# A change to a kernel

A Trainium2 kernel in Tile. Each change is traced through the code before it is run; then its result is given, and at the end why.

## The inputs

From the reference program:

~~~python
kernel_name = 'mk_adaln_ffn_d2_seqx_r4_59dd1c'
~~~

The reference program's inputs, by name, type and shape:

~~~text
x: float32 [8, 256, 512]
itok_Bx257_0_4111: int32 [8, 257]
itok_B_37_3939: int32 [8]
itok_B_0_6: int32 [8]
L0_cond_Wq: float32 [512, 512]
L0_cond_Wk: float32 [256, 512]
L0_cond_Wv: float32 [256, 512]
L0_cond_Wo: float32 [512, 512]
L0_cond_q_norm_scale: float32 [64]
L0_cond_k_norm_scale: float32 [64]
L0_cond_k_blocks: float32 [4112, 4, 16, 64]
L0_cond_v_blocks: float32 [4112, 4, 16, 64]
L0_ffn_gate_w: float32 [8, 512]
L0_ffn_W: float32 [512, 512]
L0_ffn_atoms: float32 [64, 4096]
L0_ffn_expert_atom_weights: float32 [8, 64]
L0_ffn_importance: float32 [8, 4096]
L0_ffn_mask_idx: int32 [4096]
L1_cond_W: float32 [512, 512]
L1_cond_A: float32 [8, 16, 512]
L1_cond_Bm: float32 [8, 512, 16]
L1_cond_scalings: float32 [8]
L1_ffn_gate_w: float32 [512, 8]
L1_ffn_fc1_w: float32 [8, 512, 512]
L1_ffn_fc1_b: float32 [8, 512]
L1_ffn_fc2_w: float32 [8, 512, 512]
L1_ffn_fc2_b: float32 [8, 512]
L1_ffn_alpha: float32 [8]
~~~

## The kernel

This version passes the check below. Parts that the changes do not touch are left out, as marked.

~~~python
from contextlib import ExitStack
import concourse.bass as bass
import concourse.tile as tile
from concourse import mybir
from concourse.masks import make_identity
from concourse._compat import with_exitstack
F32 = mybir.dt.float32
I32 = mybir.dt.int32
AF = mybir.ActivationFunctionType
ALU = mybir.AluOpType
AX = mybir.AxisListType
PSUM = bass.MemoryType.PSUM
DRAM = bass.MemoryType.DRAM
P = 128
B, T, D = 8, 256, 512
N = B * T
NT = N // P
NTB = N // 512
KC = D // P
H, G, HD = 8, 4, 64
HALF = HD // 2
# ... lines 22 to 25 left out
E = 8
HR = P // 2
# ... lines 28 to 30 left out
NSQ = NSC // 4
# ... lines 32 to 41 left out
class Plan:
    PAIRED, FULL = 128 * HR, 256 * HR
    def __init__(self, full, side, tiles):
        self.full = list(range(E)) + [e for e in range(E) for _ in range(full[e] - 1)]
        self.side = [e for e in range(E) for _ in range(side[e])]
        self.tiles = tiles
        self.F, self.D = len(self.full), len(self.side)
        self.n = self.F + self.D
        self.by_expert = []
        for e in range(E):
            t = P + HR * side[e]
            u = t + P * (full[e] - 1)
            early = self.FULL + P * e
            second = self.PAIRED + HR * (self.F + sum(side[:e])) - P
            whole = self.FULL + P * (E + sum(full[:e]) - e) - t
            first = HR * self.F - u
            self.by_expert.append((t, u, early + 1, second - early, whole - second, first - whole))
# ... lines 59 to 61 left out
def two_layer_kernel(ctx: ExitStack, tc: tile.TileContext, io: dict, out: bass.AP):
    nc = tc.nc
    ctx.enter_context(nc.allow_non_contiguous_dma(reason="small index, scale and bias loads"))
    const = ctx.enter_context(tc.tile_pool(name="const", bufs=1))
    dram = ctx.enter_context(tc.tile_pool(name="dram", bufs=1, space=DRAM))
    kv_new = dram.tile([N, 2 * G * HD], F32, name="kv_new")
# ... lines 68 to 71 left out
    ident = const.tile([P, P], F32, name="ident")
    make_identity(nc, ident)
    lg0 = const.tile([P, NT, E], F32, name="lg0")
    RK, BW = 16, 32
    aTg = const.tile([P, KC, B, BW], F32, name="aTg")
    GB = const.tile([P, B // 4, D], F32, name="GB")
    def in_a_row(products, late=False):
        for j, product in enumerate(products):
            if j == 0:
                first = product()
                if late:
                    tc.keep_in_program_order(first)
# ... lines 84 to 100 stand in the diff
        for d in range(KC):
            nc.tensor.transpose(pt[:, d, :], parts[:, d * P : (d + 1) * P], ident)
        nc.vector.tensor_reduce(
            dst,
            pt.rearrange("p d (o c) -> p d c o", o=KC)[:, :, :E, :],
            AX.X,
            ALU.add,
        )
    def routing_constants(pool, plan=None, late=False, quads=False):
        after = tc.keep_in_program_order if late else lambda ins: ins
# ... lines 111 to 139 left out
        if plan:
            fixed_i = pool.tile([P, 6, E], I32, name="fixed_i")
            for j, values in enumerate(zip(*plan.by_expert)):
# ... lines 143 to 174 left out
        part = pool.tile([P, 1], F32, name="part")
        after(nc.vector.tensor_copy(part, part_i))
# ... lines 177 to 180 left out
        return earlier, ahead, same_e, below_e, count, tok, part, fixed, ones
    def ranks(*args):
        return finished(ranks_in_parts(*args))
    def ranks_in_parts(pool, psum, consts, sel, tags=("route_a", "route_b")):
# ... lines 185 to 188 left out
        pst = psum.tile([n, P], F32, name="pst", tag=tags[0])
        nc.tensor.transpose(pst, flat_sel, ident)
# ... lines 191 to 226 left out
        at = pool.tile(each, F32, name="at")
# ... lines 228 to 252 left out
    def fill_slots(keep, pool, psum, tag, consts, slot, rem, cf, n, at_once, quads, ways=1, hots=None):
        count, tok, part = consts[4:7]
# ... lines 255 to 264 left out
        wide = P // ways if ways > 1 else 2 * n
# ... lines 266 to 326 left out
        if ways > 1:
            parts = pool.tile([P, P], F32, name="parts")
# ... lines 329 to 349 left out
    def route_early(keep, pool, psum, consts, sel, coef, tag, hots):
# ... lines 351 to 353 left out
        _, prk = yield from ranks_in_parts(pool, psum, consts, sel, ("misc", "misc"))
# ... lines 355 to 374 left out
        slot = pool.tile([P, 2 * nt], F32, name="slot")
# ... lines 376 to 381 left out
    def route(keep, pool, psum, consts, plan, sel, coef, tag, beside=None, skip=0, quads=False):
# ... lines 383 to 431 left out
        slot = pool.tile(both, F32, name="slot")
# ... lines 433 to 450 left out
        filled = finished(
# ... lines 452 to 474 left out
        at = pool.tile(each, F32, name="at")
# ... lines 476 to 511 left out
        slot = pool.tile([P, 2 * NT], F32, name="slot")
# ... lines 513 to 542 left out
    def shifted_exp(pool, val, ex):
        each = list(val.shape)
        mx = pool.tile(each[:2], F32, name="mx")
# ... lines 546 to 550 left out
    def normalized(pool, val):
        each = list(val.shape)
        sm = pool.tile(each[:2], F32, name="sm")
# ... lines 554 to 578 left out
    def columns(lists, s):
        first, have = [(f, have) for f, have in lists if f <= s][-1]
# ... lines 581 to 592 left out
    def multiplied(py, xT, weights, experts):
# ... lines 594 to 603 left out
        in_a_row(
# ... lines 605 to 614 left out
    def transposed(dst, src):
        for k in range(KC):
            nc.tensor.transpose(dst[:, k, :], src[:, k * P : (k + 1) * P], ident)
    def turned(pool, psum, xs, copy=nc.vector.tensor_copy):
        pa = psum.tile([P, KC, P], F32, name="pa")
        transposed(pa, xs)
        xsT = pool.tile([P, KC, P], F32, name="xsT")
        copy(xsT, pa)
# ... lines 623 to 640 left out
    op = ost.enter_context(tc.tile_pool(name="op", bufs=1, side="right"))
    woT = op.tile([P, KC, D], F32, name="woT")
    gwo = op.tile([P, KC, BW], F32, name="gwo")
    nc.gpsimd.memset(gwo, 0.0)
    oTs = {}
    def load_delta(half, pool, engines, bufs, tag="raw", paced=False, cuts=1):
        dsrc = delta_d[: D * D, :].rearrange("(c p r) e -> c p r e", p=P, r=D)
        QD = D // 4
        places = [(k, slice(j * QD, (j + 1) * QD)) for k in range(HK) for j in range(4)]
        raws = []
        def read():
            k, cols = places[len(raws)]
            raw = pool.tile([P, QD, E], F32, name="raw", tag=tag, bufs=bufs)
            nc.sync.dma_start(raw, dsrc[half * HK + k][:, cols, :])
            raws.append(raw)
        for _ in range(bufs):
            read()
        for n, (k, cols) in enumerate(places):
            for part in range(cuts):
                yield
                step = QD // cuts
                first = cols.start + part * step
                copy = engines[n % len(engines)](
                    delta[half][:, k, :, first : first + step],
                    raws[n][:, part * step : (part + 1) * step, :].rearrange("p r e -> p e r"),
                )
                if paced:
                    tc.keep_in_program_order(copy)
# ... lines 669 to 676 left out
    def output_rows(i, psum, pool, tag="misc"):
        ph = psum.tile([P, D], F32, name="ph", tag=tag)
        for k in range(KC):
            nc.tensor.matmul(
                ph,
                oTs[i // 2][:, k, (i % 2) * P : (i % 2 + 1) * P],
# ... lines 683 to 685 left out
            )
            if k == KC // 2 - 1:
                yield
        h = pool.tile([P, D], F32, name="h", bufs=2)
        nc.scalar.copy(h, ph)
        nc.scalar.dma_start(h_d[i * P : (i + 1) * P, :], h)
    EARLY = 9
    WO = {(b, 3): b - 1 for b in range(1, 6)}
    WO |= {(6, 1): 5, (6, 3): 6, (7, 1): 7, (7, 3): 8}
    with ExitStack() as att:
        ap = att.enter_context(tc.tile_pool(name="ap", bufs=1))
        wq = ap.tile([P, KC, 512], F32, name="wq")
        idxp = att.enter_context(tc.tile_pool(name="idxp", bufs=2))
        qtp = att.enter_context(tc.tile_pool(name="qtp", bufs=3))
        kvp = [att.enter_context(tc.tile_pool(name="kvp0", bufs=1))]
        place_ap = att.enter_context(tc.tile_pool(name="place_ap", bufs=1))
        put_i = place_ap.tile([P, NSC], I32, name="put_i")
# ... lines 703 to 706 left out
        dp = proj.enter_context(tc.tile_pool(name="dp", bufs=1))
        wkv = dp.tile([P, KC, 512], F32, name="wkv")
        blocks = [
            dp.tile([P, KC, 512], F32, name=f"xb{j}", tag="xb", bufs=2) for j in range(NTB + 1)
# ... lines 711 to 713 left out
        gw = ap.tile([P, KC, BW], F32, name="gw")
# ... lines 715 to 718 left out
        eaw = dp.tile([E, 2, ATOMS], F32, name="eaw")
        nc.scalar.dma_start(eaw[:, 0, :], io["eaw"])
        nc.sync.dma_start(blocks[0], xsrc[:, :, :512])
        kv_i = ap.tile([P, B], I32, name="kv_i")
        nc.sync.dma_start(kv_i, io["kv_lens"].partition_broadcast(P))
        inv = dp.tile([P, HALF], F32, name="inv")
        nc.sync.dma_start(inv, io["inv_freq"].partition_broadcast(P))
        gains = {}
        for src in ("k_scale", "q_scale"):
            gains[src] = dp.tile([P, HD], F32, name=f"gain_{src}")
# ... lines 729 to 731 left out
        nc.sync.dma_start(blocks[1], xsrc[:, :, 512:1024])
        imp = dp.tile([P, NSC, E], F32, name="imp")
# ... lines 734 to 737 left out
        mcol_i = dp.tile([P, NSC], I32, name="mcol_i")
# ... lines 739 to 743 left out
        for j in range(2):
            atoms.append(dp.tile([P, P, NSQ], F32, name=f"atoms{j}", tag="spread", bufs=2))
# ... lines 746 to 753 left out
        for j in range(2, NTB + 1):
            cols = slice(j % NTB * 512, (j % NTB + 1) * 512)
            nc.sync.dma_start(blocks[j], xsrc[:, :, cols])
# ... lines 757 to 759 left out
        emx = dp.tile([E, 1], F32, name="emx")
        nc.vector.tensor_reduce(emx, share, AX.X, ALU.max, negate=True)
        esm = dp.tile([E, 1], F32, name="esm")
        nc.scalar.activation(share, share, AF.Exp, bias=emx, accum_out=esm)
        nc.vector.reciprocal(esm, esm)
        nc.vector.tensor_scalar(share, share, esm, None, ALU.mult)
        nc.vector.tensor_copy(eaw[:, 1, :], share)
        kcos = dp.tile([P, NT, HD], F32, name="kcos")
        ksin = dp.tile([P, NT, HD], F32, name="ksin")
        qcos = ap.tile([P, NT, HD], F32, name="qcos")
        qsin = ap.tile([P, NT, HD], F32, name="qsin")
        lo_, hi_ = slice(0, HALF), slice(HALF, HD)
        rot = ExitStack()
        wp = rot.enter_context(tc.tile_pool(name="wp", bufs=1, side="right"))
# ... lines 774 to 822 left out
        WU = 3 * P
# ... lines 824 to 858 left out
        NCOL = B // 2
# ... lines 860 to 869 left out
        part = ap.tile([P, 3], F32, name="part")
        nc.vector.tensor_copy(part, part_i)
        odd = part[:, 2:3]
        def of_partition(name, by_batch):
            pairs = by_batch.rearrange("p (c o) -> p o c", o=2)
            dst = ap.tile([P, NCOL], F32, name=name)
# ... lines 876 to 894 left out
        slots = WIN // BLOCK
# ... lines 896 to 922 left out
        held = ap.tile([P, NCOL], F32, name="held")
# ... lines 924 to 930 left out
        far = dp.tile([P, WIN], F32, name="far")
        nc.vector.tensor_copy(far, far_i)
        slot_at = ap.tile([P, 1], F32, name="slot_at")
        nc.vector.tensor_scalar(slot_at, part[:, 0:1], float(BLOCK), None, ALU.mult)
        nc.vector.tensor_scalar(far, far, slot_at, None, ALU.subtract)
        near = []
        for col in range(NCOL):
            n = dp.tile([P, WIN], F32, name=f"near{col}")
# ... lines 939 to 943 left out
            near.append(n)
        def find_blocks(psum, rs):
# ... lines 946 to 950 left out
            nc.vector.tensor_tensor(
                each,
                held[:, :, None, None].to_broadcast(full),
                ident.rearrange("p (o q) -> p o q", o=2)[:, None, :, 32 : 32 + NCAND]
# ... lines 955 to 957 left out
            pc = psum.tile([P, NCB], F32, name="pc", tag="psd")
# ... lines 959 to 965 left out
            nc.scalar.copy(cand, pc)
# ... lines 967 to 973 left out
            pb = psum.tile([P, NCOL, 2, 4], F32, name="pb", tag="psd")
# ... lines 975 to 983 left out
            for o in range(2):
                nc.scalar.copy(
# ... lines 986 to 988 left out
        j_i = dp.tile([P, B, NCAND], I32, name="j_i")
# ... lines 990 to 1010 left out
        code_i = dp.tile([P, B, NCAND], I32, name="code_i")
# ... lines 1012 to 1016 left out
        nc.vector.tensor_tensor(code0, code0, tbase, ALU.add)
        tbase_r = tbase.rearrange("p b j -> p (b j)")
        code_r = code0.rearrange("p b j -> p (b j)")
        idx_old = ap.tile([P, B, NCK], I32, name="idx_old")
        idx_new = ap.tile([P, B, NCK], I32, name="idx_new")
# ... lines 1022 to 1028 stand in the diff
            nc.vector.tensor_scalar(t, t, 0.5, None, ALU.is_lt)
            which = idxp.tile([P, NCB], F32, name="which")
            nc.vector.scalar_tensor_tensor(
                which, code_r, offb, t, ALU.add, ALU.mult
            )
# ... lines 1034 to 1046 left out
            nc.vector.tensor_scalar(idx_old[:, b, :], old, offb, None, ALU.add)
# ... lines 1048 to 1050 left out
        def gather_old(b):
            r = b % 3
            kv_rows[b] = [
                kvp[r // 2].tile([P, 2 * G * HD], F32, name=f"kv{r}", bufs=NCK)
# ... lines 1055 to 1069 left out
        def squares(src, heads, pool):
            sq = pool.tile([P, heads, HD], F32, name="sq")
# ... lines 1072 to 1075 left out
        def rotated(i, heads, src, ctab, stab, dst, pool):
            full = [P, heads, HD]
            half = [P, heads, HALF]
            xb = pool.tile(full, F32, name="xrot")
            for dst_h, src_h in ((lo_, hi_), (hi_, lo_)):
                nc.vector.tensor_tensor(
                    xb[:, :, dst_h],
                    src[:, :, src_h],
                    stab[:, i, None, dst_h].to_broadcast(half),
                    ALU.mult,
                )
            nc.vector.tensor_tensor(
                dst, src, ctab[:, i, None, :].to_broadcast(full), ALU.mult
            )
            nc.vector.tensor_tensor(dst, dst, xb, ALU.add)
        def query_parts(i, xcols, psum, tag, pool, early=False):
            pq = psum.tile([P, H * HD], F32, name="pq", tag=tag)
# ... lines 1093 to 1098 left out
            q3 = pq.rearrange("p (h d) -> p h d", d=HD)
            qr = pool.tile([P, H, HD], F32, name="qr")
            rotated(i, H, q3, qcos, qsin, qr, pool)
            ms = squares(q3, H, pool)
            by, eps = 1.0 / (HD * SCALE * SCALE), epss[:, 1:2]
            if early:
                nc.scalar.activation(ms, ms, AF.Sqrt, bias=eps, scale=by)
                nc.vector.reciprocal(roots[:, i, :], ms)
# ... lines 1107 to 1114 left out
        def queries_turned(qrs, psum, tag):
            QT = qtp.tile([P, KC, T], F32, name="QT")
            for t, qr in enumerate(qrs):
# ... lines 1118 to 1137 left out
        with proj:
            qp = proj.enter_context(tc.tile_pool(name="qp", bufs=3))
            psq = proj.enter_context(tc.tile_pool(name="psq", bufs=3, space=PSUM))
            dw = proj.enter_context(tc.tile_pool(name="dw", bufs=3))
            psd = proj.enter_context(tc.tile_pool(name="psd", bufs=3, space=PSUM))
            def keys_values(i):
                xb = blocks[i // 4]
# ... lines 1145 to 1166 left out
            QD = D // 4
            w0s = {}
            def load_base(c, part):
                cols = slice(part * QD, (part + 1) * QD)
                w0s[c, part] = dw.tile([P, QD], F32, name="w0", bufs=4)
                nc.sync.dma_start(w0s[c, part], io["w0T"][c * P : (c + 1) * P, cols])
            def spread_base(c, part):
                cols = slice(part * QD, (part + 1) * QD)
                w0 = w0s.pop((c, part))
                spread = dp.tile([P, QD, E], F32, name="spread", bufs=2)
# ... lines 1177 to 1198 left out
            pw = [
# ... lines 1200 to 1230 left out
            place = dp.tile([P, NSC], F32, name="place")
# ... lines 1232 to 1235 left out
            aside_i = dp.tile([P, NSC], I32, name="aside_i")
            nc.gpsimd.iota(aside_i, pattern=[[0, NSC]], base=D * D, channel_multiplier=1)
            aside = dp.tile([P, NSC], F32, name="aside")
            nc.vector.tensor_copy(aside, aside_i)
            nc.vector.tensor_tensor(aside, aside, place, ALU.subtract)
            below = dp.tile([P, P], F32, name="below")
# ... lines 1242 to 1251 left out
            again = dp.tile([P, NSC], F32, name="again")
            def sum_same(k):
                prow = psd.tile([P, P], F32, name="prow", tag="psd")
                nc.tensor.transpose(
                    prow, mcol[:, k : k + 1].to_broadcast([P, P]), ident
                )
                same = dw.tile([P, P], F32, name="same")
# ... lines 1259 to 1261 left out
                before = dw.tile([P, P], F32, name="before")
# ... lines 1263 to 1274 left out
                nc.scalar.copy(sums[:, k, :], psm)
# ... lines 1276 to 1280 left out
            def later(tile, src, rs):
                nc.scalar.copy(tile[:, 0, :1], rs[:, :1])
# ... lines 1283 to 1311 left out
            qq = proj.enter_context(tc.tile_pool(name="qq", bufs=2, side="right"))
            QTs, rows = {}, {}
            for b in range(2):
                rows[b] = [
                    query_rows(
                        i, blocks[NTB][:, :, i * P : (i + 1) * P], psq, "pkv", qq, early=True
                    )
                    for i in range(2 * b, 2 * b + 2)
# ... lines 1320 to 1335 stand in the diff
        wop = att.enter_context(tc.tile_pool(name="wop", bufs=1))
        kvp.append(att.enter_context(tc.tile_pool(name="kvp1", bufs=1)))
        bp = att.enter_context(tc.tile_pool(name="bp", bufs=2))
        xq = att.enter_context(tc.tile_pool(name="xq", bufs=2))
        sp = att.enter_context(tc.tile_pool(name="sp", bufs=4))
        er = att.enter_context(tc.tile_pool(name="er", bufs=1))
        ps_s = att.enter_context(tc.tile_pool(name="ps_s", bufs=2, space=PSUM))
        ps_p = att.enter_context(tc.tile_pool(name="ps_p", bufs=2, space=PSUM))
        ps_o = att.enter_context(tc.tile_pool(name="ps_o", bufs=2, space=PSUM))
        def queries(b):
            xb = xq.tile([P, KC, T], F32, name="xb", bufs=3)
            nc.sync.dma_start(xb, xsrc[:, :, b * T : (b + 1) * T])
            def tile_of(t):
                qr = yield from query_parts(
                    2 * b + t, xb[:, :, t * P : (t + 1) * P], ps_o, "misc", xq
# ... lines 1351 to 1353 left out
        def turn_query(b, t, qr):
# ... lines 1355 to 1357 left out
            def turn():
                pt = ps_o.tile([P, KC, P], F32, name="pt", tag="misc")
                for m in range(KC):
                    nc.tensor.transpose(pt[:, m, :], qflat[:, m * P : (m + 1) * P], ident)
                nc.scalar.copy(QTs[b][:, :, t * P : (t + 1) * P], pt)
            to_turn.append(turn)
        def prepared(b):
            kvs = kv_rows[b]
            KT = bp.tile([P, G // 2, 2 * WIN], F32, name="KT")
            for u in range(G // 2):
                pk = ps_o.tile([P, NCK, P], F32, name="pk", tag="misc")
                for c in range(NCK):
                    nc.tensor.transpose(
                        pk[:, c, :], kvs[c][:, u * P : (u + 1) * P], ident
# ... lines 1372 to 1379 left out
            mask = bp.tile([P, T // P, WU], F32, name="mask")
            for t in range(T // P):
                nc.vector.scalar_tensor_tensor(
                    mask[:, t, :],
                    posb[:, t * P : t * P + WU],
                    NEG * 1e-4,
                    band,
                    ALU.mult,
# ... lines 1388 to 1418 stand in the diff
                    op0=ALU.add,
                    op1=ALU.max,
                    accum_out=mx[:, r : r + 1],
                )
                ss.append(s)
            m = 2 * u + j
            root = roots[:, 2 * b + t, 2 * m : 2 * m + 2]
            nc.vector.scalar_tensor_tensor(mx, mx, -1.0, root, ALU.mult, ALU.mult)
            for r in range(2):
                nc.scalar.activation(
                    ss[r],
                    ss[r],
                    AF.Exp,
                    bias=mx[:, r : r + 1],
# ... lines 1433 to 1451 stand in the diff
                for r in range(2):
# ... lines 1453 to 1466 stand in the diff
                lambda k=k: nc.tensor.matmul(
                    pg[k * BW : (k + 1) * BW, :],
                    gwo[:, k, :],
                    oTs[b][:, k, :],
# ... lines 1471 to 1475 left out
            parts = sp.tile([P, T], F32, name="parts", bufs=1)
            nc.vector.tensor_copy(parts, pg)
            yield
            pt = ps_o.tile([P, T // P, P], F32, name="pt", tag="misc")
            for t in range(T // P):
                nc.tensor.transpose(pt[:, t, :], parts[:, t * P : (t + 1) * P], ident)
# ... lines 1482 to 1495 left out
        def start_sums(b):
            rows = slice(b * T, (b + 1) * T)
            xin = xq.tile([P, T // P, D], F32, name="xin", tag="xb", bufs=3)
# ... lines 1499 to 1503 left out
        def find_first():
            first = slice(0, PLAN0.tiles)
            hot = []
            def hots(j):
                if j % 8 == 0:
                    hot.append(xq.tile([P, 8, P], F32, name="hot", tag="xb", bufs=3))
                return hot[-1][:, j % 8 : j % 8 + 4, :]
            choose(er, first)
            yield
            found = yield from route_early(
# ... lines 1514 to 1520 stand in the diff
        with tc.manual_schedule(engines={mybir.EngineType.PE}):
            finished(prepared(0))
            beside = iter(())
            for b in range(B):
                if b + AHEAD < B:
                    if b + AHEAD > 2:
                        find_rows(b + AHEAD)
                    gather_old(b + AHEAD)
# ... lines 1529 to 1535 stand in the diff
                tiles = queries(b + 2) if b < B - 2 else [None, None]
                if b < B - 2:
                    start_sums(b)
                if b == B - 3:
                    start_sums(b + 1)
                    start_sums(b + 2)
                if b == 1:
                    for rest in sums_d:
                        nc.sync.dma_start(rest[N:, :], zero)
                if b == 2:
# ... lines 1546 to 1552 stand in the diff
                        copies = (nc.scalar.copy, nc.scalar.copy)
                    elif WO.get((b, step)) is not None:
                        unit = output_rows(WO[b, step], ps_o, sp)
                    keys = iter(())
                    if step == 1 and b + 1 < B:
# ... lines 1558 to 1583 stand in the diff
                        pass
                    if last:
                        weigh_values(*last[:3], last[4])
                    if (b, step) == (4, 2):
                        beside = find_first()
# ... lines 1589 to 1594 left out
                    if step == 1 and b + 1 < B:
                        ks = range(min(LATER * b, NSC), min(LATER * (b + 1), NSC))
                        if ks:
                            held = bp.tile([P, 1], F32, name="held")
                            nc.vector.tensor_scalar(
                                held, readies[b + 1][1][:, 0, :1], 1.0, None, ALU.is_lt
                            )
                            entries = bp.tile([P, len(ks), E], F32, name="entries")
                            nc.vector.tensor_scalar(
                                entries, sums[:, ks[0] : ks[-1] + 1, :], held, None, ALU.mult
# ... lines 1605 to 1611 stand in the diff
            weigh_values(*last[:3], last[4])
            finished(gate_rows(B - 1))
    def load_cond(pool):
        wc = pool.tile([P, KC, D], F32, name="wc")
        nc.scalar.dma_start(wc, io["w1T"].rearrange("(c p) o -> p c o", p=P))
        return wc
    def other_side(srcs, dst, psum, tag="misc"):
        pw = psum.tile([P, KC, P], F32, name="pw", tag=tag)
        for k, src in enumerate(srcs):
            nc.tensor.transpose(pw[:, k, :], src, ident)
        nc.any.tensor_copy(dst, pw.rearrange("p c r -> p (c r)"))
    def load_adapters(keep, fold):
# ... lines 1624 to 1627 left out
        gw1 = keep.tile([P, KC, BW], F32, name="gw1")
        nc.gpsimd.memset(gw1, 0.0)
        nc.scalar.dma_start(gw1[:, :, :E], io["gate1"].rearrange("(c p) e -> p c e", p=P))
# ... lines 1631 to 1651 left out
        pick = keep.tile([P, B, BW], F32, name="pick")
        nc.gpsimd.memset(pick, 0.0)
        nc.vector.tensor_scalar(pick[:, :, :RK], colf, 0.0, None, ALU.is_equal)
        scaled = fold.tile([P, B, BW], F32, name="scaled")
        nc.vector.tensor_scalar(scaled, pick, scal, None, ALU.mult)
        return aT, bT, gw1, use, pick, scaled
    def fold_adapters(keep, fold, psum, aT, bT, gw1, use, pick, scaled):
        an = keep.tile([P, D], F32, name="an")
        bn = fold.tile([P, KC, P], F32, name="bn")
        other_side([aT[:, k, :] for k in range(KC)], an, psum, "pga0")
        other_side(
            [bT[:, k * P : (k + 1) * P] for k in range(KC)], bn.rearrange("p c r -> p (c r)"), psum, "pga1"
        )
        for g in range(B // 4):
            pgb = psum.tile([P, D], F32, name="pgb", tag="misc" if g else "pga0")
# ... lines 1667 to 1673 left out
            nc.scalar.copy(GB[:, g, :], pgb)
        pbg = psum.tile([P, E], F32, name="pbg", tag="pga1")
        for k in range(KC):
            nc.tensor.matmul(
                pbg, bn[:, k, :], gw1[:, k, :E], start=(k == 0), stop=(k == KC - 1)
            )
        for b in range(B):
            nc.vector.tensor_scalar(
# ... lines 1682 to 1688 stand in the diff
            return pool.tile(shape, F32, name=name, tag=tag)
        for d in range(KC):
            pga = psum.tile([P, B, BW], F32, name="pga", tag=f"pga{d // 2}")
            nc.tensor.matmul(
                pga, an[:, d * P : (d + 1) * P], pick, start=True, stop=True
            )
            nc.scalar.copy(aTg[:, d], pga)
        seen_through(
            gwc,
# ... lines 1698 to 1705 stand in the diff
        for d in range(KC):
            gates = aTg[:, d, :, RK : RK + E]
            nc.vector.tensor_tensor(
                gates, gates, gwc[:, d, None, :].to_broadcast([P, B, E]), ALU.add
            )
# ... lines 1711 to 1715 left out
    def slots0(lists, owner_i, s0, end, plan=None):
        with ExitStack() as ffn:
            sx = ffn.enter_context(tc.tile_pool(name="sx0", bufs=4))
            sw = ffn.enter_context(tc.tile_pool(name="sw0", bufs=2))
            ps_a = ffn.enter_context(tc.tile_pool(name="ps_a0", bufs=2, space=PSUM))
            ps_y = ffn.enter_context(tc.tile_pool(name="ps_y0", bufs=3, space=PSUM))
            yield ps_y
            F = plan.F if plan else 0
# ... lines 1724 to 1727 left out
            def turn(s):
                copy = nc.scalar.copy if plan and s < E else nc.vector.tensor_copy
                return turned(sw, ps_a, xs.pop(s), copy)
# ... lines 1731 to 1734 left out
            for s in range(s0, end):
                if plan and s < F:
                    experts = [plan.full[s]]
                else:
# ... lines 1739 to 1741 left out
                    experts = [own[j]] + ([plan.side[j]] if plan else [])
                if s + AHEAD_ROWS < end:
                    fetch(s + AHEAD_ROWS)
                py = ps_y.tile([P, D], F32, name="py")
                multiplied(py, xT.pop(s), lambda k: delta[k // HK][:, k % HK], experts)
                y = sx.tile([P, D], F32, name="y")
                _, token, weight = columns(lists, s)
# ... lines 1749 to 1756 left out
    with ExitStack() as ffn:
        tp = ffn.enter_context(tc.tile_pool(name="tp0", bufs=1))
        lp = ffn.enter_context(tc.tile_pool(name="lp", bufs=1))
        ps_r = ffn.enter_context(tc.tile_pool(name="ps_r", bufs=1, space=PSUM))
        relayout = load_delta(1, lp, (nc.gpsimd.tensor_copy, nc.scalar.copy), 8)
# ... lines 1762 to 1764 left out
        for _ in relayout:
# ... lines 1766 to 1768 left out
        def beside_routing():
            for i in range(EARLY + 2, NT):
                finished(output_rows(i, ps_y0, tp, "py"))
            for _ in range(SOME):
# ... lines 1773 to 1776 left out
        lists0.append((E, found))
        owner0.append(owner_i)
    ost.close()
    wp1 = ctx.enter_context(tc.tile_pool(name="wp1", bufs=1, side="right"))
# ... lines 1781 to 1783 left out
    def load_first(e, after):
        nc.scalar.copy(w1[:, 0, e, :1], after[:, :1])
        nc.sync.dma_start(w1[:, :, e, :], io["fc1_w"][e].rearrange("(c p) o -> p c o", p=P))
    def load_second(part, e, after=None):
        if after is not None:
            nc.scalar.copy(w2[part][:, 0, e, :1], after[:, :1])
        nc.sync.dma_start(
            w2[part][:, :, e, :],
            io["fc2_w"][e].rearrange("(c p) o -> p c o", p=P)[:, PARTS2[part]],
# ... lines 1793 to 1796 left out
    rdy = ready1.enter_context(tc.tile_pool(name="rdy", bufs=1, side="right"))
    wc = load_cond(rdy)
# ... lines 1799 to 1801 left out
    def run_rest(left_i, places, run):
        with tc.If(number(left_i, 2 * N) > 0):
            with tc.tile_pool(name="mk", bufs=1) as mk:
                used_i = mk.tile([P, 1], I32, name="used_i")
                with ExitStack() as tables:
                    mp = tables.enter_context(tc.tile_pool(name="mp", bufs=1))
                    ps = tables.enter_context(tc.tile_pool(name="ps_m", bufs=1, space=PSUM))
                    have = route_rest(mk, mp, ps, places, used_i)
                with tc.For_i(0, number(used_i, NREST), 1) as s:
                    one = []
                    for j, of_all in enumerate(have):
                        one.append(mk.tile([P, 1], of_all.dtype, name=f"one{j}"))
# ... lines 1814 to 1824 left out
    for _ in run0:
        pass
    def rest0(lists, owner_i):
        for _ in slots0(lists, owner_i, 0, 1):
            pass
    run_rest(left_i, places, rest0)
    with ExitStack() as cond:
# ... lines 1832 to 1842 stand in the diff
        x1T = xtp.tile([P, KC, N], F32, name="x1T")
        ps_c = cond.enter_context(tc.tile_pool(name="ps_c", bufs=5, space=PSUM))
        quads = [[2 * (4 * g + j) + t for j in range(4)] for g in range(B // 4) for t in range(2)]
        def read(i):
            part = [
# ... lines 1848 to 1850 left out
            for j in range(2):
                nc.sync.dma_start(part[j], sums_d[j][i * P : (i + 1) * P, :])
            nc.vector.tensor_tensor(part[0], part[0], part[1], ALU.add)
            return part[0]
        def turn(i, x1, pool, tag):
            pt = pool.tile([P, KC, P], F32, name="pt", tag=tag)
            for k in range(KC):
                nc.tensor.transpose(pt[:, k, :], x1[:, k * P : (k + 1) * P], ident)
            nc.scalar.copy(x1T[:, :, i * P : (i + 1) * P], pt)
        def inner(q):
            px = ps_l.tile([P, P], F32, name="px", tag="route_a")
            in_a_row(
                lambda j=j, k=k: nc.tensor.matmul(
                    px[j * BW : (j + 1) * BW, :],
# ... lines 1865 to 1872 left out
            xa = xab.tile([P, P], F32, name="xa")
            nc.scalar.copy(xa, px)
            pl = ps_l.tile([P, 4, BW], F32, name="pl", tag="route_b")
            nc.tensor.transpose(pl.rearrange("p j c -> p (j c)"), xa, ident)
            nc.vector.tensor_copy(lg1[:, 4 * q : 4 * q + 4, :], pl[:, :, RK : RK + E])
            return xa
        def outer(q, xa):
            pcs = [ps_c.tile([P, D], F32, name="pc") for i in quads[q]]
            in_a_row(
                lambda j=j: nc.tensor.matmul(
                    pcs[j],
                    xa[j * BW : (j + 1) * BW, :],
                    GB[j * BW : (j + 1) * BW, q // 2, :],
# ... lines 1886 to 1890 left out
            for j, (i, pc) in enumerate(zip(quads[q], pcs)):
                for k in range(KC):
                    nc.tensor.matmul(
                        pc,
                        x1T[:, k, i * P : (i + 1) * P],
                        wc[:, k, :],
# ... lines 1897 to 1899 left out
                g = xab.tile([P, D], F32, name="g", tag="g", bufs=2)
                nc.scalar.copy(g, pc)
                at = (4 * q + j) * P
                nc.scalar.dma_start(g_d[at : at + P, :], g)
        with ExitStack() as held:
# ... lines 1905 to 1908 left out
            for q, quad in enumerate(quads):
                for j, i in enumerate(quad):
                    turn(i, x1[i], *((ps_c, "pc") if q == 0 and j else (ps_t, "pt")))
                xas.append(inner(q))
            for i in x1:
                tc.keep_in_program_order(
# ... lines 1915 to 1942 left out
    def slots1(lists, owner_i, s0, end, plan=None):
        with ExitStack() as moe:
# ... lines 1945 to 1950 left out
            F = plan.F if plan else 0
# ... lines 1952 to 2005 left out
            def second_half(s, hs):
                py = ps_y.tile([P, D], F32, name="py")
# ... lines 2008 to 2014 left out
                _, token, weight = columns(lists, s)
# ... lines 2016 to 2025 left out
            for s in range(s0, end):
                had = first_half(s, xT.pop(s))
# ... lines 2028 to 2067 left out
):
# ... lines 2069 to 2076 left out
    half = np.arange(HALF, dtype=np.float32) / np.float32(HALF)
# ... lines 2078 to 2119 left out
~~~

## The check

Each version is built for the chip and then run in the instruction-level simulator with its race detector on. The run must end, and the outputs must be finite and agree with the reference within bounds. A version can fail by a data race, a semaphore race, a deadlock, NaN or inf, wrong values, a read of memory that it has not written, or a refusal by the build. The simulator fills memory that was never written with NaN and refuses most reads of bytes that still belong to an earlier tile. Tile gives a tile its slot at its first write; tiles of one tag take their slots in the order in which the code first writes them, while other ready work may be reordered; a deadlock over slots is found when the kernel is built.

## Change 1, to the kernel above

~~~diff
--- before.py
+++ after.py
@@ -84,17 +84,19 @@
             else:
                 with tc.high_priority():
                     tc.keep_in_program_order(product())
-    def seen_through(dst, blocks, gate, pool, banks, copy, **tags):
-        acc = banks("acc", [P, D])
+    def seen_through(dst, blocks, gate, wns, pool, banks, copies, **tags):
         for o in range(KC):
             pw = banks("pw", [P, KC, P])
             for k, src in enumerate(blocks(o)):
                 nc.tensor.transpose(pw[:, k, :], src, ident)
-            wn = pool.tile([P, D], F32, name="wn", **tags)
-            copy(wn, pw.rearrange("p c r -> p (c r)"))
-            nc.tensor.matmul(
-                acc[o * BW : (o + 1) * BW, :], gate[:, o, :], wn, start=True, stop=True
-            )
+            copies[o % 2](wns[o], pw.rearrange("p c r -> p (c r)"))
+        acc = banks("acc", [P, D])
+        in_a_row(
+            lambda o=o: nc.tensor.matmul(
+                acc[o * BW : (o + 1) * BW, :], gate[:, o, :], wns[o], start=True, stop=True
+            )
+            for o in reversed(range(KC))
+        )
         parts = pool.tile([P, D], F32, name="parts", **tags)
         nc.scalar.copy(parts, acc)
         pt = banks("pt", [P, KC, P])
@@ -1022,7 +1024,9 @@
         def find_rows(b):
             offb = off[:, b : b + 1]
             t = idxp.tile([P, NCB], F32, name="t")
-            nc.vector.tensor_scalar(t, tbase_r, offb, None, ALU.add)
+            first = nc.vector.tensor_scalar(t, tbase_r, offb, None, ALU.add)
+            if b > 2:
+                tc.keep_in_program_order(first)
             nc.vector.scalar_tensor_tensor(
                 t, t, float(T - 1), t, ALU.subtract, ALU.mult
             )
@@ -1320,16 +1324,27 @@
                 ]
                 if b == 0:
                     QTs[b] = queries_turned(rows[b], psd, "psd")
+            wns = [
+                half[:, j * D : (j + 1) * D]
+                for half in (
+                    dp.tile([P, QD, E], F32, name="wn", tag="spread", bufs=2).rearrange(
+                        "p a e -> p (a e)"
+                    )
+                    for _ in range(2)
+                )
+                for j in range(2)
+            ]
             seen_through(
                 gwo[:, :, :E],
                 lambda o: [woT[:, k, o * P : (o + 1) * P] for k in range(KC)],
                 gw,
+                wns,
                 qq,
                 lambda name, shape: psd.tile(
                     shape, F32, name=name, tag="pw0" if name == "acc" else "psd",
                     bufs=1 if name == "acc" else 3,
                 ),
-                nc.scalar.copy,
+                (nc.scalar.copy, nc.vector.tensor_copy),
             )
             QTs[1] = queries_turned(rows[1], psd, "psd")
         otp = ost.enter_context(tc.tile_pool(name="otp", bufs=1, side="right"))
@@ -1388,31 +1403,29 @@
                     ALU.min,
                 )
             readies[b] = KT, mask
-        def scores(b, t, u):
+        def scores(b, t, u, j):
             QT, (KT, mask) = QTs[b], readies[b]
-            pss = []
-            for m in (2 * u, 2 * u + 1):
-                ps = ps_s.tile([P, 2, 512], F32, name="ps")
-                pss += [(m, r, ps[:, r, :WU]) for r in range(2)]
-            for m, r, part in pss:
+            m = 2 * u + j
+            ps = ps_s.tile([P, 2, 512], F32, name="ps")
+            for r in range(2):
                 nc.tensor.matmul(
-                    part,
+                    ps[:, r, :WU],
                     QT[r * HD : (r + 1) * HD, m, t * P : (t + 1) * P],
                     KT[r * HD : (r + 1) * HD, u, t * P : t * P + WU],
                     start=True,
                     stop=True,
                 )
-            return [part for _, _, part in pss], mask, sp.tile([P, 4], F32, name="sm")
+            return ps, mask
         def softmax(b, t, u, j, had):
-            pss, mask, sm4 = had
-            sm = sm4[:, 2 * j : 2 * j + 2]
-            mx = sp.tile([P, 2], F32, name="mx")
+            ps, mask = had
+            sm = sp.tile([P, 2], F32, name="sm", bufs=2)
+            mx = sp.tile([P, 2], F32, name="mx", bufs=2)
             ss = []
             for r in range(2):
                 s = sp.tile([P, WU], F32, name="s", bufs=6)
                 nc.vector.tensor_tensor_reduce(
                     out=s,
-                    in0=pss[2 * j + r],
+                    in0=ps[:, r, :WU],
                     in1=mask[:, t, :],
                     scale=1.0,
                     scalar=NEG,
@@ -1433,19 +1446,25 @@
                     scale=root[:, r : r + 1],
                     accum_out=sm[:, r : r + 1],
                 )
-            return ss
-        def turn_shares(j, ss, pT, copies):
+            nc.vector.reciprocal(sm, sm)
+            wide = oTs[b][:, m, t * P : (t + 1) * P]
+            nc.scalar.copy(
+                wide.rearrange("p (r d) -> p r d", d=HD),
+                sm[:, :, None].to_broadcast([P, 2, HD]),
+            )
+            return ss, wide
+        def turn_shares(j, shares, pT, copies):
+            ss, wide = shares
             for r in range(2):
-                pp = ps_p.tile([P, WU], F32, name="pp")
-                for c in range(3):
-                    nc.tensor.transpose(
-                        pp[:, c * P : (c + 1) * P], ss[r][:, c * P : (c + 1) * P], ident
-                    )
-                copies[r](pT[:, r, :, j, :], pp.rearrange("p (c q) -> p c q", q=P))
+                pp = ps_p.tile([P, 4, P], F32, name="pp")
+                parts = [ss[r][:, c * P : (c + 1) * P] for c in range(3)] + [wide] * r
+                for c, part in enumerate(parts):
+                    nc.tensor.transpose(pp[:, c, :], part, ident)
+                n = len(parts)
+                copies[r](pT[:, 3 * r : 3 * r + n, j, :], pp[:, :n, :])
         def weigh_values(b, t, u, pT):
             kvs, oT = kv_rows[b], oTs[b]
-            po2 = ps_o.tile([P, 2, 2, P], F32, name="po", tag="misc")
-            po, pr = po2[:, 0], po2[:, 1]
+            po = ps_o.tile([P, 2, P], F32, name="po", tag="misc")
             o = oT[:, 2 * u : 2 * u + 2, t * P : (t + 1) * P]
             v0 = G * HD + 2 * u * HD
             for c in range(3):
@@ -1453,14 +1472,11 @@
                     nc.tensor.matmul(
                         po[r * HD : (r + 1) * HD].rearrange("p m q -> p (m q)"),
                         kvs[t + c][:, v0 + r * HD : v0 + (r + 1) * HD],
-                        pT[:, r, c].rearrange("p m q -> p (m q)"),
+                        pT[:, 3 * r + c].rearrange("p m q -> p (m q)"),
                         start=(c == 0),
                         stop=(c == 2),
                     )
-            for j in range(2):
-                nc.tensor.transpose(pr[:, j, :], o[:, j, :], ident)
-            nc.scalar.copy(o, pr)
-            nc.vector.tensor_tensor(o, po, o, ALU.mult)
+            nc.vector.tensor_tensor(o, po, pT[:, 6], ALU.mult)
         def gate_rows(b):
             pg = ps_o.tile([P, T], F32, name="pg", tag="misc")
             in_a_row(
@@ -1514,7 +1530,7 @@
                 dpool, er, ps_o, consts0, sel0[:, first, :], coef0[:, first, :], "e", hots
             )
             lists0.append((0, found))
-        last = None
+        last, none = None, iter(())
         def turn_last(j):
             if last:
                 turn_shares(j, last[3][j], last[4], copies)
@@ -1529,7 +1545,7 @@
                     gather_new(b + AHEAD)
                 if b == B - 2:
                     beside = load_delta(
-                        0, xq, (nc.scalar.copy,), 3, tag="xb", paced=True, cuts=2
+                        0, xq, (nc.vector.tensor_copy,), 3, tag="xb", paced=True, cuts=2
                     )
                     next(beside)
                 oTs[b] = otp.tile([P, KC, T], F32, name="oT", bufs=4)
@@ -1546,7 +1562,7 @@
                     consts0 = finished(making0)
                 for step in range(4):
                     t, u = step // 2, step % 2
-                    unit = iter(())
+                    unit = none
                     copies = (nc.scalar.copy, nc.vector.tensor_copy)
                     if step % 2 == 0 and tiles[t]:
                         unit = tiles[t]
@@ -1558,26 +1574,22 @@
                         keys = prepared(b + 1)
                     if step == 1 and b:
                         gate = gate_rows(b - 1)
-                    had = scores(b, t, u)
+                    filled = unit is not none
+                    had = [scores(b, t, u, 0)]
+                    if filled:
+                        had.append(scores(b, t, u, 1))
                     turn_last(0)
-                    shares = [softmax(b, t, u, 0, had)]
+                    shares = [softmax(b, t, u, 0, had[0])]
                     if step in (1, 2) and b:
                         next(gate, None)
                     next(unit, None)
                     next(keys, None)
                     if (4, 2) < (b, step) < (6, 0):
                         next(beside, None)
+                    if not filled:
+                        had.append(scores(b, t, u, 1))
                     turn_last(1)
-                    shares.append(softmax(b, t, u, 1, had))
-                    nc.vector.reciprocal(had[2], had[2])
-                    nc.scalar.copy(
-                        oTs[b][:, 2 * u : 2 * u + 2, t * P : (t + 1) * P].rearrange(
-                            "p m (r d) -> p m r d", d=HD
-                        ),
-                        had[2].rearrange("p (m r) -> p m r", r=2)[:, :, :, None].to_broadcast(
-                            [P, 2, 2, HD]
-                        ),
-                    )
+                    shares.append(softmax(b, t, u, 1, had[1]))
                     for _ in unit:
                         pass
                     for _ in keys:
@@ -1605,7 +1617,7 @@
                             )
                             for j, k in enumerate(ks):
                                 add_delta(k, entries[:, j, :])
-                    pT = sp.tile([P, 2, 3, 2, P], F32, name="pT", bufs=1)
+                    pT = sp.tile([P, 7, 2, P], F32, name="pT", bufs=1)
                     last = b, t, u, shares, pT
             for j in range(2):
                 turn_last(j)
@@ -1682,7 +1694,7 @@
                 pick[:, b, RK : RK + E], pbg, use[:, b : b + 1], None, ALU.mult
             )
         return an, gw1, pick
-    def fold_gate(an, gw1, pick, wc, wns, gwc, psum, banks):
+    def fold_gate(an, gw1, pick, wc, wns, pool, gwc, psum, banks):
         free = iter(banks)
         def bank(name, shape):
             pool, tag = (psum, "acc") if name == "acc" else next(free)
@@ -1698,8 +1710,9 @@
             lambda o: [wc[:, k, o * P : (o + 1) * P] for k in range(KC)],
             gw1,
             wns,
+            pool,
             bank,
-            nc.scalar.copy,
+            (nc.scalar.copy, nc.vector.tensor_copy),
             tag="g",
             bufs=2,
         )
@@ -1832,11 +1845,15 @@
         xab = cond.enter_context(tc.tile_pool(name="xab", bufs=4, side="right"))
         ps_t = cond.enter_context(tc.tile_pool(name="ps_t1", bufs=1, space=PSUM))
         ps_l = cond.enter_context(tc.tile_pool(name="ps_l", bufs=1, space=PSUM))
-        with tc.tile_pool(name="ps_g", bufs=1, space=PSUM) as ps_g:
+        with (
+            tc.tile_pool(name="ps_g", bufs=1, space=PSUM) as ps_g,
+            tc.tile_pool(name="fw", bufs=1, side="right") as fw,
+        ):
             gwc = xab.tile([P, KC, E], F32, name="gwc", bufs=1)
             folding = fold_adapters(rp0, rp0, ps_g, *adapters)
             banks = [(ps_t, "pt"), (ps_g, "misc"), (ps_l, "route_a"), (ps_l, "route_b"), (ps_g, "misc")]
-            fold_gate(*folding, wc, xab, gwc, ps_g, banks)
+            wns = [fw.tile([P, D], F32, name=f"wn{o}") for o in range(KC)]
+            fold_gate(*folding, wc, wns, xab, gwc, ps_g, banks)
         dst_.close()
         rp = ctx.enter_context(tc.tile_pool(name="rp", bufs=1))
         xtp = cond.enter_context(tc.tile_pool(name="xtp", bufs=1, side="right"))
~~~

### Trace

Step 1. The hunks in diff order:
- `seen_through` takes `wns` and `copies`. The four PSUM copies now go to given tiles, `acc` is requested later, and its four matmuls run as a row in reversed `o`.
- `find_rows` keeps its first VectorE instruction in program order for `b > 2`.
- The first `seen_through` call takes `wns` from two `dp` tiles of tag "spread" (bufs=2).
- `scores` makes one `ps` [P,2,512] per `j`. `softmax` owns `sm` and `mx` (bufs=2 each), does the reciprocal, and writes `wide` into `oTs[b]`.
- `turn_shares` also transposes `wide` for r=1. `pp` is [P,4,P] and `pT` is [P,7,2,P].
- `weigh_values` drops the `pr` transposes and multiplies by `pT[:, 6]`.
- The delta copies move from ScalarE to VectorE.
- The step loop issues `scores(..., 1)` early only when a unit exists. The block that wrote the reciprocals at the end of the step is gone.
- `fold_gate` takes `pool`, and a new pool `fw` holds four [P,D] tiles.

Step 2. `seen_through`, shapes. A "wn" tile is [P, QD, E] with QD=128, E=8, so 1024 floats, which gives two halves of D=512. The list has four entries, indexed by `wns[o]` for o=0..3. Each is written by `copies[o % 2](wns[o], ...)` before its matmul reads it. The matmuls write partitions 96..127, 64..95, 32..63 and 0..31 of `acc`. By the Trainium skill's PSUM page, `first_mm` clears bits per bank and per written quadrant, so reversing separate quadrants destroys nothing, and each is a single-matmul group. All 128 partitions are filled before `nc.scalar.copy(parts, acc)`.

Step 3. `fold_gate` arguments. The call passes three values of `folding`, then `wc, wns, xab, gwc, ps_g, banks`, matching `(an, gw1, pick, wc, wns, pool, gwc, psum, banks)`. `bank` unpacks its own local `pool`. It is asked for pw four times and pt once, and `banks` has five entries. `acc` takes its own tag. `fw` opens after `xab` on the right side and closes before `xtp` opens there. Its 8 KiB is smaller than the 32 KiB of `x1T` that follows, though `dst_` is still open then and its contents are left out, so the total cannot be formed.

Step 4. "spread" slots. Both slots must be free of earlier `spread` or `atoms` tiles. The calls of `spread_base` are left out, so this is not decided by printed lines.

Step 5. PSUM totals in attention. `ps_s` has 2 tiles of 4 KiB, 4 banks. `pp` is 4*128*4 = 2048 bytes, one bank, times 2. `ps_o` has 2 banks. The sum is 8.

Step 6. Layout of the weights. r=0 copies `pp[:, :3]` to `pT[:, 0:3, j]`; r=1 copies four blocks to `pT[:, 3:7, j]`. `weigh_values` reads `pT[:, 3 * r + c]`, 0..2 and 3..5. Block 6 is `wide` transposed: row r*64+d, column q holds 1/sum of head r. `po` is indexed the same way, [r*64+d, j, q], and `o` is [P,2,P]. The values agree, with one PSUM operand for the multiply.

Step 7. `s` slots. A step makes 4 tiles out of bufs=6. softmax j=0 needs 4+2=6. softmax j=1 needs two more, and `turn_last(0)` precedes it on PE. `sm` and `mx` at bufs=2 are released by VectorE and ScalarE work only. This is sound.

Step 8. `oT` slots. Question: does PE now need `oTs[b]` earlier than before, and is its slot free by then? `oTs[b] = otp.tile([P, KC, T], F32, name="oT", bufs=4)`. Readers include `output_rows(i)` through `oTs[i // 2]`. By `WO`, rows 0..4 run at (1,3), (2,3), (3,3), (4,3), (5,3); row 5 at (6,1), row 6 at (6,3), row 7 at (7,1), row 8 at (7,3).
- b=0..3: four free slots.
- b=4: tile 0 is read by rows 0 and 1, done at (2,3). Free.
- b=5: tile 1 is read by rows 2 and 3, done at (4,3). Free.
- b=6: tile 2 is read by rows 4 and 5, and row 5 runs at (6,1). Tiles 3, 4 and 5 still await rows 6 to 11. So all four slots are held until row 5 has been multiplied at step (6,1).

Step 9. PE order at (6,0) and (6,1). The loop stands under `tc.manual_schedule(engines={mybir.EngineType.PE})`, so PE takes its instructions as the code writes them. The first write of `oTs[6]` is `nc.scalar.copy(wide..., sm...)` in `softmax(6, 0, 0, 0, ...)`. It cannot get a slot until the matmuls of `output_rows(5, ...)` are past.
At (6,1) the new order on PE is: `scores(6,0,1,0)`; `scores(6,0,1,1)`, because the unit is filled; `turn_last(0)`; only then `next(unit, None)`, which issues the first half of row 5; and `for _ in unit` issues the rest. `turn_last(0)` calls `turn_shares` with the shares of (6,0), and for r=1 transposes `wide`, a slice of `oTs[6]`.
The circle is: transpose of `wide` waits for the ScalarE write of `oTs[6]`; that write waits for tile 2's slot; tile 2 is released only after row 5's matmuls; those stand behind the transpose in PE order.

Step 10. Does the older code escape the same circle? There PE first read `oTs[6]` in `nc.tensor.transpose(pr[:, j, :], o[:, j, :], ident)` inside `weigh_values`, called at (6,1) after `for _ in unit: pass`. Row 5 was already issued, so the slot came free. The diff removes exactly that late read and puts an earlier one in its place. The same pattern returns at b=7: tile 3 is held by row 7 at (7,1).

Step 11. Could another slot open for `oTs[6]`? Rows 9 and 10 are beyond `EARLY = 9`, and `beside_routing` starts at row 11 after the loop, so tiles 4 and 5 stay live; tile 3 waits for rows 6 and 7. None opens. The `elif WO.get((b, step))` branch is reached at step 1, since the first branch needs `step % 2 == 0`.

Step 12. Remaining places. `keep_in_program_order(first)` in `find_rows` follows code order, and its inputs come from earlier lines. The VectorE delta copies read SBUF and write SBUF. The overwrite of `wide` by `o` comes after its transposes in code, and Tile orders that pair.

Step 13. Ranking. The `oT` circle is fixed by PE's written order and by a count of four slots, so it holds on every schedule and should be met while the kernel is being built. The unseen "spread" calls and the space for `fw` are only open points. The forecast is a deadlock over the slots of `oT` at b=6, step 1.

Verdict before the run: it deadlocks (chance of passing: 6 in 100).

### Result

The version deadlocked.

~~~text
DeadlockException: Deadlock detected!
Tile oT_3983 (needed by I-4008, InstTensorCopy from kernel.py::1451) is waiting for a slot of tag 'oT' (without tag= or offset=, a tile's tag is its name) of pool 'otp' (bufs=4); all of that tag's slots are held by oT_2305, oT_2725, oT_3125, oT_3595.
Tile sm_4064 (needed by I-4071, InstActivation from kernel.py::1441) is waiting for a slot of tag 'sm' (without tag= or offset=, a tile's tag is its name) of pool 'sp' (bufs=2); all of that tag's slots are held by sm_3998, sm_4023.
Tile raw_4141 (needed by I-4142, InstDMACopy from kernel.py::656) is waiting for a slot of tag 'xb' of pool 'xq' (bufs=3); all of that tag's slots are held by raw_3979, raw_3981, raw_4044.
If the tiles on a line above must be live at the same time, raise bufs= for their tag or give some of them another tag.
  line 2133, in kernel: with tile.TileContext(nc) as tc:
~~~

## Trying a fix

Steps 8 to 10 found it: I-4008, the copy at line 1451, waits for `oT_3983`, which is `oTs[6]`, with all four `otp` slots held. Rows 5 and 7 must precede the early transposes of `wide`; moving `WO` supplies that without more space.

~~~diff
--- before.py
+++ after.py
@@ -694,5 +694,5 @@
     EARLY = 9
     WO = {(b, 3): b - 1 for b in range(1, 6)}
-    WO |= {(6, 1): 5, (6, 3): 6, (7, 1): 7, (7, 3): 8}
+    WO |= {(6, 0): 5, (6, 1): 6, (6, 3): 7, (7, 1): 8}
     with ExitStack() as att:
         ap = att.enter_context(tc.tile_pool(name="ap", bufs=1))
~~~

Row 5 now stands on PE at (6,0), where `tiles[t]` is None and `turn_last(0)` reads only `oTs[5]`; row 7 is past before b=7. Both slots then open before `wide` is transposed. The new unit at (6,0) takes one of two `misc` banks, before `po` is requested. The waits on `sm` and `raw` likely only followed the circle, but the delta copies kept in order on VectorE, partly driven from left-out lines, remain a risk. Chance of passing: 80 in 100.

The patched version passed the check.

The run confirms that the build orders the program and that its outputs agree in the simulator; it was not run on a chip. The patch cures the fault and keeps all of change 1. It gives up the row beside step (7,3). Moving rows 6 to 8 was not tested apart from row 5. "`turn_last(0)` reads only `oTs[5]`" is too narrow: it also transposes the `ss` tiles of (5,3).

## Why change 1 failed

Where no other slot can open, a matmul whose read holds the slot has to stand, in PE's written order, ahead of the first PE instruction that needs the tile waiting for that slot. The rule comes from `manual_schedule`, the slot count of the tag and the message.

On a chip. The build stops while the instructions are being ordered, so no program exists and nothing reaches a chip.

The trace in hindsight. The forecast was right, by the true cause. Steps 8, 9 and 10 decided it, and they hold. Step 9 leaves out `next(gate, None)`, which comes between `turn_last(0)` and `next(unit, None)` and changes nothing in the circle. Step 7 calls `sm` sound from its engines; it left out that the ScalarE copy reading `sm` also waits for the `oT` slot, which is how `sm` came into the message. The b=7 circle of step 10 was never run alone; the patched version puts row 7 at (6,3), ahead of it. Step 4 rested on left-out lines and step 3 left the space open. The patched version keeps both changes, which settles those doubts for the check.

To carry over. When a change makes an engine held to program order read a tile earlier, find that tile's first write, and count the slots of its tag. Where none is free by then, check that the reads which must finish to free one do not wait for the new read: those on the same engine have to stand ahead of it, and those on another engine must not depend on anything behind it.
